# Bidirectional selective scans with group norm, then a generated-weight convolution block

A Trainium2 kernel in raw Bass, and a series of changes to it. Each change is traced through the code, then its result is given.

The scan stage runs 256 tiles, each as a forward and a reverse unit of 16 channel-state pairs. The sync engine spills `delta` and `du` to DRAM and reloads them spread over 128 partitions into a four-slot `decay` ring and five `drive` slots. The scalar engine exponentiates the decays, the vector engine scans the pairs and prepares the next unit, gpsimd forms five of the drives and multiplies states by `c_rep`, and the tensor engine projects, spreads and sums in PSUM. Counting semaphores between the five queues order everything, with waits computed from the unit and pair number. Later stages apply the group norm, build convolution weights, run two convolutions with batch statistics and add the residual.

## The inputs

The reference program's inputs, by name, type and shape:

~~~text
x: float32 [8, 64, 128, 128]
L0_conv_row_in_w: float32 [256, 64]
L0_conv_row_conv_w: float32 [128, 1, 4]
L0_conv_row_conv_b: float32 [128]
L0_conv_row_xp_w: float32 [36, 128]
L0_conv_row_dt_w: float32 [128, 4]
L0_conv_row_dt_b: float32 [128]
L0_conv_row_A_log: float32 [128, 16]
L0_conv_row_D: float32 [128]
L0_conv_row_out_w: float32 [64, 128]
L0_conv_col_in_w: float32 [256, 64]
L0_conv_col_conv_w: float32 [128, 1, 4]
L0_conv_col_conv_b: float32 [128]
L0_conv_col_xp_w: float32 [36, 128]
L0_conv_col_dt_w: float32 [128, 4]
L0_conv_col_dt_b: float32 [128]
L0_conv_col_A_log: float32 [128, 16]
L0_conv_col_D: float32 [128]
L0_conv_col_out_w: float32 [64, 128]
L0_conv_gn_w: float32 [64]
L0_conv_gn_b: float32 [64]
L1_conv_origin_weight: float32 [73728]
L1_conv_P_weight: float32 [40, 73728]
L1_conv_new_param: float32 [40]
L1_conv_bn1_gamma: float32 [64]
L1_conv_bn1_beta: float32 [64]
L1_conv_bn2_gamma: float32 [64]
L1_conv_bn2_beta: float32 [64]
~~~

## The kernel

This version passes the check below. Parts that the changes do not touch are left out, as marked.

~~~python
from contextlib import ExitStack
import concourse.bass as bass
from concourse import mybir
F32 = mybir.dt.float32
ALU = mybir.AluOpType
ACT = mybir.ActivationFunctionType
P = 128
BATCH, CH, SIDE = 8, 64, 128
DI, NS, DTR, TAPS = 128, 16, 4, 4
SEQS = 8
PX = SEQS * SIDE
HALF = 512
PAD = SIDE + 2 * (TAPS - 1)
TILES = BATCH * SIDE // SEQS
GROUPS = DI // 8
FWD, REV = 0, 1
GN_GROUPS, EPS = 4, 1e-5
KEYS = 40
KTAPS = 9
KSIZE = CH * CH * KTAPS
PAIRS = 16
QUADS = PAIRS // 2
BY_POOL = (2, 5, 8, 11, 14)
NG = len(BY_POOL)
NV = PAIRS - NG
D_RING, H_RING, R_RING = 4, 4, 8
AHEAD = 2
QUAD_DMAS, PAIR_DMAS = 4, 2
def at_least(engine, semaphore, value):
    if isinstance(value, int) and value <= 0:
        return
    engine.wait_ge(semaphore, value)
def group_of(q):
    half, r = divmod(q, 8)
    k, jp = divmod(r, 2)
    return half, k, jp
def vector_before(q):
    return sum(1 for n in range(q) if n not in BY_POOL)
def pool_before(q):
    return sum(1 for n in range(q) if n in BY_POOL)
class Step:
    def __init__(self, kind, half, pe, act):
        self.kind, self.half, self.pe, self.act = kind, half, pe, act
# ... lines 44 to 47 left out
Z = (("z", 0, 11, 12), ("z", 1, 11, 12))
OUT_0 = (("out", 0, 15, 15),)
SOFTPLUS = ((5, 0), (5, 1), (6, 2), (6, 3))
DU = (9, 10)
GATE_1, GATE_0 = 3, 13
GATHER_LAG = 5
ADD_UD = (6, 14)
def plan(d, nxt):
    n1, n2, n3 = (NEXT_1, NEXT_2, NEXT_3) if nxt else ((), (), ())
    rows = n1 + OUT_1 + n2 + Z + n3 if d == FWD else n1 + n2 + n3 + OUT_0
    return [Step(*row) for row in rows]
BEFORE = [Step(kind, half, 0, 0) for kind in ("x", "dt", "ds", "b", "c") for half in range(2)]
N_FWD, N_REV = len(plan(FWD, True)), len(plan(REV, True))
Z_TAKEN = 1 + [(s.kind, s.half) for s in plan(FWD, True)].index(("z", 1))
OUT_1_DONE = 1 + [(s.kind, s.half) for s in plan(FWD, True)].index(("out", 1))
def steps_before(i, d):
    return len(BEFORE) + (N_FWD + N_REV) * i + N_FWD * d
def scan_stage(nc, xs, rec, weights, consts, spill):
    with ExitStack() as ctx:
        def sb(name, shape, dt=F32):
            return ctx.enter_context(nc.sbuf_tensor(name, shape, dt))
        def pb(name, shape):
            return ctx.enter_context(nc.psum_tensor(name, shape, F32))
        def sem(name):
            return ctx.enter_context(nc.semaphore(name))
# ... lines 73 to 89 left out
        u = [sb(f"u{d}", [P, PX]) for d in range(2)]
        zs = sb("zs", [P, PX])
        b_rep = [sb(f"b_rep{d}", [P, PX]) for d in range(2)]
        c_rep = [sb(f"c_rep{d}", [P, PX]) for d in range(2)]
        e_abs = sb("e_abs", [P, PX])
        e_one = sb("e_one", [P, PX])
        e_log = sb("e_log", [P, PX])
        vpos = sb("vpos", [P, PX])
        delta = [sb(f"delta{d}", [P, PX]) for d in range(2)]
        du = [sb(f"du{d}", [P, PX]) for d in range(2)]
        decay = sb("decay", [P, D_RING, 2, 2 * HALF])
        drive = sb("drive", [P, NG, 2 * HALF])
        state = sb("state", [P, H_RING, 2 * HALF])
        read = sb("read", [P, R_RING, 2, HALF])
        gated = sb("gated", [P, 2, HALF])
        o_sb = sb("o_sb", [CH, 2, HALF])
        pair_ps = [pb(f"pair_ps{n}", [P, 2 * HALF]) for n in range(2)]
        y_bank = [pb(f"y_bank{n}", [P, HALF]) for n in range(2)]
        p_bank = [pb(f"p_bank{n}", [P, HALF]) for n in range(2)]
        s_load = sem("weights_loaded")
        s_prep = sem("weights_prepared")
        s_dtw = sem("dt_weights_multiplied")
        s_exp_a = sem("a_exponentiated")
        s_x = sem("x_loaded")
        s_proj = sem("projection_ready")
        s_evac = sem("projection_taken")
        s_soft = sem("softplus_parts")
        s_du = sem("du_halves")
        s_spill = sem("delta_and_du_stored")
        s_quad = [sem(f"delta_quad_loaded{m}") for m in range(D_RING)]
        s_dug = [sem(f"du_pair_loaded{g}") for g in range(NG)]
        s_decay_v = sem("decay_in_sbuf")
        s_decay_g = sem("decay_in_psum")
        s_du_b = sem("du_spread")
        s_drive_v = sem("drive_by_vector")
        s_drive_g = sem("drive_by_gpsimd")
        s_state = sem("state_ready")
        s_read = sem("read_ready")
        s_ysum = sem("y_quad_summed")
        s_ud = sem("u_times_d_added")
        s_gate = sem("gated_ready")
        s_store = sem("rec_stored")
        def seqs(ap):
            return ap.rearrange("p (s t) -> p s t", t=SIDE)
        def inner(ap, d):
            v = seqs(ap)
            return v[:, :, 1:SIDE] if d == FWD else v[:, :, 0:SIDE - 1]
        def first(ap, d):
            v = seqs(ap)
            return v[:, :, 0:1] if d == FWD else v[:, :, SIDE - 1:SIDE]
        def px(h):
            return slice(h * HALF, (h + 1) * HALF)
        def twice(ap):
            return ap.unsqueeze(1).broadcast_to([P, 2, HALF])
        def ring_quad(q):
            return (q // 2) % D_RING
        block = ctx.enter_context(nc.Block())
        def over_tiles(engine, body, tail):
            body(0, None, 0, 0)
            with engine.Fori(1, TILES - 1) as i:
                body(i, 0, 0, 0)
            body(TILES - 1, 0, 0, 1)
            body(TILES, 0, 1, 1)
            with engine.Fori(TILES + 1, 2 * TILES - 1) as i:
                body(i, 1, 1, 1)
            body(2 * TILES - 1, 1, 1, None)
            tail(2 * TILES)
        def units(i, cur, nxt):
            for d in (FWD, REV):
                yield 2 * i + d, d, cur if d == FWD else nxt, PAIRS * (2 * i + d)
        @block.sync
        def _(sp):
            def load(dst, src):
                sp.dma_start(dst, src).then_inc(s_load, 16)
            for s in range(2):
                w = weights[s]
                for half in range(2):
                    load(in_t[s][64 * half:64 * half + 64, :], w["in_t"])
                for m, pair in enumerate(((3, 2), (1, 0), (2, 3), (0, 1))):
                    for half in range(2):
                        row = w["conv_t"][pair[half]:pair[half] + 1, :]
                        load(taps[s][64 * half:64 * half + 64, m, :],
                             bass.AP(row.tensor, row.offset, [[0, 64], [1, DI]]))
                load(xp_t[s][:, :], w["xp_t"])
                load(xp_dt[s][:, :], w["xp_dt"])
                load(dt_t[s][:, :], w["dt_t"])
                load(out_t[s][:, :], w["out_t"])
                load(a_neg[s][:, :], w["a_log"])
                load(cols[s][:, :], w["cols"])
            load(sel_f[:, :], consts)
            def load_x(tile):
                x = xs[bass.ds(tile, 1)].rearrange("n c (s t) -> (n c) s t", t=SIDE)
                sp.dma_start(xt[0:64, :, 3:3 + SIDE], x).then_inc(s_x, 16)
                sp.dma_start(xt[64:128, :, 4:4 + SIDE], x).then_inc(s_x, 16)
            def group_rows(dram, half, k, j):
                return bass.AP(dram.tensor, dram.offset + (32 * j + 8 * k) * PX + half * HALF,
                               [[0, NS], [PX, 8], [1, HALF]])
            def load_quad(d, m):
                half, k, _ = group_of(2 * m)
                for j in range(4):
                    dst = decay[:, m % D_RING, j // 2, (j % 2) * HALF:(j % 2 + 1) * HALF]
                    sp.dma_start(dst, group_rows(spill["delta"][d], half, k, j)
                                 ).then_inc(s_quad[m % D_RING], 16)
            def load_drive(d, g):
                half, k, jp = group_of(BY_POOL[g])
                for b in range(2):
                    sp.dma_start(drive[:, g, b * HALF:(b + 1) * HALF],
                                 group_rows(spill["du"][d], half, k, 2 * jp + b)
                                 ).then_inc(s_dug[g], 16)
            def spill_unit(U, d, taken):
                sp.wait_ge(s_du, 2 * U + 2)
                sp.dma_start(spill["du"][d], du[d][:, :]).then_inc(s_spill, 16)
                sp.wait_ge(s_evac, taken)
                sp.dma_start(spill["delta"][d], delta[d][:, :]).then_inc(s_spill, 16)
                sp.wait_ge(s_spill, 32 * (U + 1))
            def store(tile, half, taken):
                sp.wait_ge(s_evac, taken)
                dst = rec[bass.ds(tile, 1)].rearrange("n c p -> (n c) p")
                sp.dma_start(dst[:, px(half)], o_sb[:, half, :]).then_inc(s_store, 16)
            sp.wait_ge(s_prep, 1)
            load_x(0)
            spill_unit(0, FWD, 6)
            for m in range(D_RING):
                load_quad(FWD, m)
            for g in range(NG):
                load_drive(FWD, g)
            def body(i, prev, cur, nxt):
                for U, d, w_next, pairs in units(i, cur, nxt):
                    start, steps = steps_before(i, d), plan(d, w_next is not None)
                    number = {(s.kind, s.half): start + n + 1 for n, s in enumerate(steps)}
                    def scanned(count):
                        sp.wait_ge(s_state, pairs + count)
                    for count in (2, 4, 6, 8):
                        scanned(count)
                        load_quad(d, 3 + count // 2)
                    if d == FWD and prev is not None:
                        store(i - 1, 1, number["out", 1])
                    if w_next is not None:
                        spill_unit(U + 1, 1 - d, number["ds", 1])
                        for g in range(3):
                            load_drive(1 - d, g)
                        load_quad(1 - d, 0)
                        scanned(12)
                        load_drive(1 - d, 3)
                        load_quad(1 - d, 1)
                    if d == FWD and nxt is not None:
                        sp.wait_ge(s_proj, number["z", 1])
                        load_x(i + 1)
                    if w_next is not None:
                        scanned(14)
                        load_quad(1 - d, 2)
                        scanned(15)
                        load_drive(1 - d, 4)
                        scanned(16)
                        load_quad(1 - d, 3)
                    if d == REV:
                        store(i, 0, number["out", 0])
            def tail(i):
                store(i - 1, 1, steps_before(i - 1, REV) + 2)
                sp.wait_ge(s_store, 16 * 2 * i)
            over_tiles(sp, body, tail)
        N_LOAD = 16 * (2 * 16 + 1)
        @block.tensor
        def _(pe):
            pe.wait_ge(s_load, N_LOAD)
            for s in range(2):
                nc.tensor.matmul(p_bank[s][:, 0:P], xp_dt[s][:, :], dt_t[s][:, :],
                                 start=True, stop=True).then_inc(s_dtw, 1)
            def conv(bank, s, d, h):
                offs = (3, 1) if d == FWD else (4, 6)
                for m in range(2):
                    mm = nc.tensor.matmul(p_bank[bank][:, :], taps[s][:, 2 * d + m, :],
                                          xt[:, 4 * h:4 * h + 4, offs[m]:offs[m] + SIDE],
                                          start=(m == 0), stop=(m == 1))
                mm.then_inc(s_proj, 1)
            def project(bank, lhs, rhs, rows=P):
                nc.tensor.matmul(p_bank[bank][0:rows, :], lhs, rhs, start=True,
                                 stop=True).then_inc(s_proj, 1)
            def add_parts(bank, h, parts):
                for n, part in enumerate(parts):
                    last = part is vpos
                    mm = nc.tensor.matmul(p_bank[bank][:, :], eye, part[:, px(h)],
                                          start=(part is e_one), stop=last)
                if last:
                    mm.then_inc(s_proj, 1)
# ... lines 275 to 299 left out
            def add_ud(d, h, s):
                nc.tensor.matmul(y_bank[h][:, :], d_diag[s][:, :], u[d][:, px(h)],
                                 start=False, stop=False, skip_group_check=True).then_inc(s_ud, 1)
# ... lines 303 to 315 left out
            for n, step in enumerate(BEFORE):
                if step.kind == "dt" and step.half == 0:
                    pe.wait_ge(s_evac, 2)
                fill(step, n % 2, n + 1, 0, FWD, 0)
            def body(i, prev, cur, nxt):
                for U, d, w_next, pairs in units(i, cur, nxt):
                    start, steps = steps_before(i, d), plan(d, w_next is not None)
# ... lines 323 to 358 left out
            def tail(i):
                for m in range(QUADS):
                    if 2 * m + GATHER_LAG >= PAIRS:
                        sum_quad(i - 1, 2 * i - 1, REV, m)
                at_least(pe, s_evac, steps_before(i - 1, REV))
                pe.wait_ge(s_gate, 2 * i)
                project(0, out_t[1][:, :], gated[:, 1, :], CH)
            over_tiles(pe, body, tail)
        @block.scalar
        def _(act):
# ... lines 369 to 371 left out
            def take(count, bank, kind, half, U, d, s, tile):
# ... lines 373 to 379 left out
                elif kind == "z":
                    at_least(act, s_gate, 2 * tile)
                    nc.scalar.activation(zs[:, dst], src, ACT.Silu).then_inc(s_evac, 1)
                elif kind == "b":
                    at_least(act, s_drive_v, NV * (U - 1))
                    at_least(act, s_drive_g, NG * (U - 1))
                    nc.scalar.copy(b_rep[d][:, dst], src).then_inc(s_evac, 1)
                elif kind == "c":
                    at_least(act, s_read, PAIRS * (U - 1))
                    nc.scalar.copy(c_rep[d][:, dst], src).then_inc(s_evac, 1)
                elif kind == "dt":
                    nc.scalar.activation(e_abs[:, dst], src, ACT.Abs, bias=cols[s][:, 1:2])
                    nc.scalar.activation(vpos[:, dst], src, ACT.Relu,
                                         bias=cols[s][:, 1:2]).then_inc(s_evac, 1)
                elif kind == "ds":
                    act.wait_ge(s_du, 2 * U + half + 1)
                    at_least(act, s_spill, 32 * (U - 1))
                    nc.scalar.copy(inner(delta[d][:, dst], d), inner(src, d)).then_inc(s_evac, 1)
                else:
                    at_least(act, s_store, 16 * (2 * tile + half - 1))
                    nc.scalar.copy(o_sb[:, half, :], p_bank[bank][0:CH, :]).then_inc(s_evac, 1)
            def softplus(U, part, taken):
# ... lines 402 to 406 left out
                    act.wait_ge(s_soft, 4 * U + 1)
                    nc.scalar.activation(e_one[:, :], e_abs[:, :], ACT.Identity,
                                         bias=1.0).then_inc(s_soft, 1)
                elif part == 2:
                    nc.scalar.activation(e_log[:, :], e_abs[:, :], ACT.Ln,
                                         bias=1.0).then_inc(s_soft, 1)
                else:
                    act.wait_ge(s_soft, 4 * U + 2)
                    nc.scalar.activation(e_one[:, :], e_one[:, :], ACT.Identity, scale=-1.0,
                                         bias=1.0).then_inc(s_soft, 1)
            def decay_pair(U, d, s, q, pairs):
                half, k, jp = group_of(q)
                act.wait_ge(s_quad[ring_quad(q)],
                            16 * QUAD_DMAS * (QUADS // D_RING * U + q // 2 // D_RING + 1))
                if q in BY_POOL:
                    act.wait_ge(s_state, pairs + q - 1)
                for b in range(2):
                    g = 4 * (2 * jp + b) + k
                    part = slice(b * HALF, (b + 1) * HALF)
                    src = inner(decay[:, ring_quad(q), jp, part], d)
                    dst = inner(pair_ps[q % 2][:, part], d) if q in BY_POOL else src
                    ins = nc.scalar.activation(dst, src, ACT.Exp, scale=a_neg[s][:, g:g + 1])
                if q in BY_POOL:
                    ins = nc.scalar.copy(first(pair_ps[q % 2][:, :], d),
                                         first(decay[:, ring_quad(q), jp, :], d))
                ins.then_inc(s_decay_g if q in BY_POOL else s_decay_v, 1)
            act.wait_ge(s_prep, 4)
            act.preload_act_table_set("natural_log_exp_and_others")
            for n, step in enumerate(BEFORE):
                take(n + 1, n % 2, step.kind, step.half, 0, FWD, 0, 0)
                if step.kind == "dt" and step.half == 1:
                    for part in range(4):
                        softplus(0, part, 4)
            for q in range(AHEAD):
                decay_pair(0, FWD, 0, q, 0)
            def body(i, prev, cur, nxt):
                for U, d, w_next, pairs in units(i, cur, nxt):
                    start, steps = steps_before(i, d), plan(d, w_next is not None)
                    for q in range(PAIRS):
                        ahead = q + AHEAD
                        if ahead >= PAIRS and w_next is not None:
                            decay_pair(U + 1, 1 - d, w_next, ahead - PAIRS, pairs + PAIRS)
                        elif ahead < PAIRS and ahead not in BY_POOL:
# ... lines 450 to 453 left out
                        for n, step in enumerate(steps):
# ... lines 455 to 457 left out
                            take(start + n + 1, (N_FWD * d + n) % 2, step.kind, step.half,
                                 U if own else U + 1, d if own else 1 - d, cur if own else w_next,
                                 i - 1 if step.kind == "out" and step.half else i)
                            silu = silu or step.kind in ("x", "z")
                        if silu:
                            act.preload_act_table_set("natural_log_exp_and_others")
                        for at, part in SOFTPLUS:
                            if at == q and w_next is not None:
                                softplus(U + 1, part, start + 4)
            def tail(i):
                take(steps_before(i - 1, REV) + 2, 0, "out", 1, 0, REV, 1, i - 1)
            over_tiles(act, body, tail)
        @block.vector
        def _(dve):
            nc.vector.memset(xt[:, :, :], 0.0).then_inc(s_prep, 1)
            nc.vector.memset(gated[:, 1, :], 0.0)
            for d in range(2):
                ins = nc.vector.memset(first(delta[d][:, :], d), 0.0)
            ins.then_inc(s_prep, 1)
            dve.wait_ge(s_load, N_LOAD)
            for s in range(2):
                tap = taps[s]
                w = in_t[s][:, 0:DI]
                nc.vector.tensor_tensor(tap[:, :, :], tap[:, :, :],
                                        w.unsqueeze(1).broadcast_to([P, 4, DI]), ALU.mult)
                for dst, c0 in ((to_b[s], DTR), (to_c[s], DTR + NS)):
                    nc.vector.tensor_copy(dst[:, :].rearrange("p (n r) -> p n r", r=8),
                                          xp_t[s][:, c0:c0 + NS].unsqueeze(2).broadcast_to([P, NS, 8]))
                nc.vector.tensor_scalar(d_diag[s][:, :], eye, cols[s][:, 2:3], None, ALU.mult)
                dve.wait_ge(s_dtw, s + 1)
                nc.vector.tensor_copy(to_dt[s][:, :], p_bank[s][:, 0:P])
                dve.wait_ge(s_exp_a, s + 1)
                nc.vector.tensor_scalar(a_neg[s][:, :], a_neg[s][:, :], -1.0, None,
                                        ALU.mult).then_inc(s_prep, 1)
            def make_du(U, d, h, count, bank):
                dve.wait_ge(s_proj, count)
                at_least(dve, s_du_b, NV * (U - 1))
                at_least(dve, s_spill, 32 * (U - 1))
                nc.vector.tensor_tensor(du[d][:, px(h)], p_bank[bank][:, :], u[d][:, px(h)],
                                        ALU.mult).then_inc(s_du, 1)
            def make_drive(U, d, q):
                half, _, _ = group_of(q)
                dve.wait_ge(s_du_b, NV * U + vector_before(q) + 1)
                ps = pair_ps[q % 2][:, :].rearrange("p (b x) -> p b x", b=2)
                nc.vector.tensor_tensor(ps, ps, twice(b_rep[d][:, px(half)]),
                                        ALU.mult).then_inc(s_drive_v, 1)
            def scan(U, d, q, pairs):
                _, _, jp = group_of(q)
                step = 1 if d == FWD else -1
                at_least(dve, s_read, pairs + q - H_RING + 1)
                if q in BY_POOL:
                    dve.wait_ge(s_decay_g, NG * U + pool_before(q) + 1)
                    dve.wait_ge(s_drive_g, NG * U + pool_before(q) + 1)
                    a = pair_ps[q % 2][:, ::step]
                    x = drive[:, pool_before(q), ::step]
                else:
                    dve.wait_ge(s_decay_v, NV * U + vector_before(q) + 1)
# ... lines 515 to 519 left out
            def gate(i, half, projected):
                dve.wait_ge(s_ysum, QUADS * (2 * i + 1) + 4 * half + 4)
                dve.wait_ge(s_ud, 4 * i + 3 + half)
                dve.wait_ge(s_evac, steps_before(i, FWD) + Z_TAKEN)
                at_least(dve, s_proj, projected)
                nc.vector.tensor_tensor(gated[:, half, :], y_bank[half][:, :], zs[:, px(half)],
                                        ALU.mult).then_inc(s_gate, 1)
            for h in range(2):
                make_du(0, FWD, h, 5 + h, h)
            def body(i, prev, cur, nxt):
                for U, d, w_next, pairs in units(i, cur, nxt):
                    start, steps = steps_before(i, d), plan(d, w_next is not None)
                    number = {(s.kind, s.half): n for n, s in enumerate(steps)}
                    for q in range(PAIRS):
# ... lines 534 to 538 left out
                        for h in range(2):
                            if q == DU[h] and w_next is not None:
                                n = number["ds", h]
                                make_du(U + 1, 1 - d, h, start + n + 1, (N_FWD * d + n) % 2)
                        if d == FWD and q == GATE_1 and prev is not None:
                            gate(i - 1, 1, steps_before(i - 1, FWD) + OUT_1_DONE)
                        if d == REV and q == GATE_0:
                            gate(i, 0, 0 if prev is None else steps_before(i, FWD))
            def tail(i):
                gate(i - 1, 1, steps_before(i - 1, FWD) + OUT_1_DONE)
            over_tiles(dve, body, tail)
        @block.gpsimd
        def _(pool):
            def make_drive(U, d, q, taken):
                half, _, _ = group_of(q)
                pool.wait_ge(s_evac, taken)
                pool.wait_ge(s_dug[pool_before(q)], 16 * PAIR_DMAS * (U + 1))
                x = drive[:, pool_before(q), :].rearrange("p (b x) -> p b x", b=2)
                nc.gpsimd.tensor_tensor(x, x, twice(b_rep[d][:, px(half)]),
                                        ALU.mult).then_inc(s_drive_g, 1)
            make_drive(0, FWD, BY_POOL[0], 8)
            def body(i, prev, cur, nxt):
                for U, d, w_next, pairs in units(i, cur, nxt):
                    start, steps = steps_before(i, d), plan(d, w_next is not None)
                    number = {(s.kind, s.half): start + n + 1 for n, s in enumerate(steps)}
                    for q in range(PAIRS):
                        half, _, jp = group_of(q)
                        pool.wait_ge(s_state, pairs + q + 1)
                        if q == 0:
                            pool.wait_ge(s_evac, start if d == REV or prev is None else start - 1)
                        at_least(pool, s_ysum, QUADS * U + q // 2 - R_RING // 2 + 1)
                        nc.gpsimd.tensor_tensor(read[:, q % R_RING],
                                                state[:, q % H_RING, :].rearrange("p (b x) -> p b x", b=2),
                                                twice(c_rep[d][:, px(half)]),
                                                ALU.mult).then_inc(s_read, 1)
                        if q % 3 == 0 and q + 5 < PAIRS:
                            make_drive(U, d, q + 5, start if d == REV or prev is None else start - 1)
                        elif q == 12 and w_next is not None:
                            make_drive(U + 1, 1 - d, BY_POOL[0], number["b", 1])
            over_tiles(pool, body, lambda i: None)
def both_halves(dram_image):
    v = dram_image.rearrange("n c (h p) -> h (n c) p", h=2)
    return v[0], v[1]
def norm_stage(nc, xs, rec, x2, gn, consts):
    with ExitStack() as ctx:
        def sb(name, shape, dt=F32):
            return ctx.enter_context(nc.sbuf_tensor(name, shape, dt))
        def sem(name):
            return ctx.enter_context(nc.semaphore(name))
        HP = SIDE * SIDE // 2
# ... lines 589 to 603 left out
        mean_ps = ctx.enter_context(nc.psum_tensor("n_mean", [P, 2], F32))
# ... lines 605 to 615 left out
        CHAIN = 9
        block = ctx.enter_context(nc.Block())
        def over_images(engine, image):
            for b in range(BATCH):
                image(b, b % 2)
        @block.sync
        def _(sp):
            sp.dma_start(gnt[:, :], gn).then_inc(s_w, 16)
            sp.dma_start(avg[:, :], consts[:, 0:P]).then_inc(s_w, 16)
            def load(b, n):
# ... lines 626 to 632 left out
                for h in range(2):
                    dst = colp[64 * h:64 * h + 64, :].rearrange("c (t r p) -> c t r p", r=SEQS, p=64)
                    src = rec[bass.ds(TILES + b * 16, 16)].rearrange("t c (r p) -> c t r p", p=SIDE)
                    for t in range(16):
                        sp.dma_start(dst[:, t], src[:, t, :, 64 * h:64 * h + 64]).then_inc(s_col, 16)
            def store(b, n):
                sp.wait_ge(s_res, b + 1)
                for h, dst in enumerate(both_halves(x2[bass.ds(b, 1)])):
                    sp.dma_start(dst, res[n][64 * h:64 * h + 64, :]).then_inc(s_out, 16)
            load(0, 0)
            load(1, 1)
# ... lines 644 to 694 left out
        def _(pe):
            pe.wait_ge(s_w, 32)
            def image(b, n):
                pe.wait_ge(s_bn, CHAIN * b + 3)
                nc.tensor.matmul(mean_ps[:, :], avg[:, :], ms[:, :], start=True,
                                 stop=True).then_inc(s_mean, 1)
            over_images(pe, image)
        @block.scalar
        def _(act):
            def image(b, n):
                act.wait_ge(s_bn, CHAIN * b + 6)
                nc.scalar.activation(sd[:, :], nv[:, :], ACT.Sqrt).then_inc(s_sd, 1)
                act.wait_ge(s_shift, b + 1)
                nc.scalar.activation(rows[n][:, :], rows[n][:, :], ACT.Silu, bias=shift[:, n:n + 1],
                                     scale=scale[:, n:n + 1]).then_inc(s_act, 1)
            over_images(act, image)
def weight_stage(nc, p_weight, origin, new_param, consts, w_conv):
    CO = 8
    CHUNK = CO * CH * KTAPS
    CHUNKS = KSIZE // CHUNK
    with ExitStack() as ctx:
        def sb(name, shape, dt=F32):
            return ctx.enter_context(nc.sbuf_tensor(name, shape, dt))
        def sem(name):
            return ctx.enter_context(nc.semaphore(name))
# ... lines 720 to 722 left out
        made = [ctx.enter_context(nc.psum_tensor(f"w_made{n}", [P, HALF], F32)) for n in range(2)]
# ... lines 724 to 729 left out
        def over_chunks(engine, chunk):
            chunk(0, 0, 0)
            chunk(1, 1, 0)
            with engine.Fori(1, CHUNKS // 2) as i:
                for n in range(2):
                    chunk(2 * i + n, n, 0)
            with engine.Fori(CHUNKS // 2, CHUNKS) as i:
                for n in range(2):
                    chunk(2 * i + n, n, 1)
        @block.sync
        def _(sp):
            for c in range(2):
                sp.dma_start(par[0:KEYS, c:c + 1], new_param).then_inc(s_par, 16)
            sp.dma_start(par[KEYS:KEYS + 1, 0:1], consts[0:1, 2 * P:2 * P + 1]).then_inc(s_par, 16)
            sp.dma_start(par[KEYS:KEYS + 1, 1:2], new_param[KEYS - 1:KEYS, :]).then_inc(s_par, 16)
            def chunk(m, n, c):
                at_least(sp, s_made, m - 1)
                at = bass.ds(m * CHUNK, CHUNK)
                sp.dma_start(keys[n][0:KEYS, :], p_weight[:, at]).then_inc(s_keys[n], 16)
                sp.dma_start(keys[n][KEYS:KEYS + 1, :], origin[:, at]).then_inc(s_keys[n], 16)
            over_chunks(sp, chunk)
# ... lines 751 to 753 left out
            def chunk(m, n, c):
                pe.wait_ge(s_keys[n], 16 * (m - n) + 32)
                at_least(pe, s_raw, m - 1)
                k = keys[n][:, :].rearrange("k (o q i t) -> k o t q i", q=2, i=CH, t=KTAPS)
                for o in range(CO // 2):
                    for t in range(KTAPS):
                        col = o * KTAPS + t
                        mm = nc.tensor.matmul(made[n][:, col:col + 1], k[:, o, t], par[:, c:c + 1],
                                              start=True, stop=True)
                mm.then_inc(s_made, 1)
            over_chunks(pe, chunk)
        @block.vector
        def _(dve):
            for c in range(2):
                nc.vector.memset(w_conv[c][:, :, :], 0.0).then_inc(s_laid, 1)
            def chunk(m, n, c):
                dve.wait_ge(s_made, m + 1)
                nc.vector.tensor_copy(raw[:, bass.ds(m, 1), :, :].rearrange("p m o t -> p (m o t)"),
                                      made[n][:, 0:CO // 2 * KTAPS]).then_inc(s_raw, 1)
# ... lines 773 to 775 left out
            for c in range(2):
                for q in range(2):
                    src = raw[64 * q:64 * q + 64, c * CHUNKS:(c + 1) * CHUNKS].rearrange(
                        "p m o t -> p t (m o)")
                    for dy, rows, m0 in ((0, 0, 0), (1, 64, 0), (2, 0, 3)):
                        dst = w_conv[c][rows:rows + 64, m0:m0 + 3, :].rearrange(
                            "p d (o q) -> p d o q", q=2)[:, :, :, q]
                        nc.vector.tensor_copy(dst, src[:, 3 * dy:3 * dy + 3, :]).then_inc(s_laid, 1)
            dve.wait_ge(s_laid, 14)
def conv_stage(nc, tag, src, dst, w, affine, bn, consts, out_affine):
    with ExitStack() as ctx:
        def sb(name, shape, dt=F32):
            return ctx.enter_context(nc.sbuf_tensor(f"{tag}_{name}", shape, dt))
        def sem(name):
            return ctx.enter_context(nc.semaphore(f"{tag}_{name}"))
        W = SIDE + 2
        BLOCKS = 16
# ... lines 793 to 804 left out
        acc = [ctx.enter_context(nc.psum_tensor(f"{tag}_acc{n}", [P, HALF], F32)) for n in range(8)]
# ... lines 806 to 817 left out
        def over_images(engine, image):
            image(0, 0)
            image(1, 1)
            with engine.Fori(1, BATCH // 2) as i:
                image(2 * i, 0)
                image(2 * i + 1, 1)
        def body_of(n, half):
            rows = slice(1, 1 + SIDE) if half == 0 else slice(0, SIDE)
            return img[n][64 * half:64 * half + 64, rows, 1:1 + SIDE]
# ... lines 827 to 831 left out
            def load(b, n):
                at_least(sp, s_conv, BLOCKS * (b - 1))
                for half in range(2):
                    sp.dma_start(body_of(n, half),
                                 src[bass.ds(b, 1)].rearrange("n c (h w) -> (n c) h w", w=SIDE)
                                 ).then_inc(s_img[n], 16)
            def store(b):
                for q in range(4):
                    sp.wait_ge(s_copy, BLOCKS * b + 4 * q + 4)
                    sp.wait_ge(s_stat, BLOCKS * b + 4 * q + 4)
                    for h, half in enumerate(both_halves(dst[bass.ds(b, 1)])):
                        sp.dma_start(half[:, 4 * q * HALF:4 * (q + 1) * HALF],
                                     out[64 * h:64 * h + 64, q % 2, :]).then_inc(s_out[q % 2], 16)
# ... lines 845 to 855 left out
        def _(pe):
# ... lines 857 to 874 left out
            pe.wait_ge(s_chain, 3)
            nc.tensor.matmul(acc[0][:, 0:2], avg[:, :], ms[:, :], start=True, stop=True).then_inc(s_mean, 1)
        @block.scalar
        def _(act):
            def activate(b, n):
                if affine is None:
                    return
                act.wait_ge(s_img[n], 16 * (b - n) + 32)
                for half in range(2):
                    v = body_of(n, half)
                    rows = slice(64 * half, 64 * half + 64)
                    nc.scalar.activation(v, v, ACT.Relu, bias=affine[rows, 1:2],
                                         scale=affine[rows, 0:1]).then_inc(s_pre, 1)
            def image(b, n):
                for m in range(BLOCKS):
                    if m == 4:
                        later(b + 1, 1 - n)
                    act.wait_ge(s_conv, BLOCKS * b + m + 1)
                    if m % 4 == 0:
                        at_least(act, s_out[m // 4 % 2], 64 * b + 32 * (m // 8))
                    nc.scalar.copy(out[:, m // 4 % 2, (m % 4) * HALF:(m % 4 + 1) * HALF],
                                   acc[m % 8][:, :]).then_inc(s_copy, 1)
# ... lines 897 to 913 left out
            def image(b, n):
                for m in range(BLOCKS):
                    dve.wait_ge(s_copy, BLOCKS * b + m + 1)
                    nc.vector.bn_stats(stats[:, bass.ds(b * BLOCKS + m, 1), :].rearrange("p o s -> p (o s)"),
                                       out[:, m // 4 % 2, (m % 4) * HALF:(m % 4 + 1) * HALF]
                                       ).then_inc(s_stat, 1)
# ... lines 920 to 942 left out
def end_stage(nc, y2, x2, out, affine):
    with ExitStack() as ctx:
        def sem(name):
            return ctx.enter_context(nc.semaphore(name))
        HP = SIDE * SIDE // 2
        y = [ctx.enter_context(nc.sbuf_tensor(f"e_y{n}", [P, HP], F32)) for n in range(2)]
        x = [ctx.enter_context(nc.sbuf_tensor(f"e_x{n}", [P, HP], F32)) for n in range(2)]
# ... lines 950 to 954 left out
        def over_images(engine, image):
            image(0, 0)
            image(1, 1)
            with engine.Fori(1, BATCH // 2) as i:
                image(2 * i, 0)
                image(2 * i + 1, 1)
        @block.sync
        def _(sp):
            def load(b, n):
                at_least(sp, s_out, 32 * (b - 1))
                for src, dst in ((y2, y[n]), (x2, x[n])):
                    for h, half in enumerate(both_halves(src[bass.ds(b, 1)])):
                        sp.dma_start(dst[64 * h:64 * h + 64, :], half).then_inc(s_in[n], 16)
            def store(b, n):
                sp.wait_ge(s_relu, b + 1)
                for h, half in enumerate(both_halves(out[bass.ds(b, 1)])):
                    sp.dma_start(half, y[n][64 * h:64 * h + 64, :]).then_inc(s_out, 16)
# ... lines 972 to 981 left out
        def _(dve):
            def image(b, n):
                dve.wait_ge(s_in[n], 32 * (b - n) + 64)
                nc.vector.scalar_tensor_tensor(out=y[n][:, :], in0=y[n][:, :], scalar=affine[:, 0:1],
                                               in1=x[n][:, :], op0=ALU.mult, op1=ALU.add).then_inc(s_add, 1)
            over_images(dve, image)
        @block.scalar
        def _(act):
            def image(b, n):
                act.wait_ge(s_add, b + 1)
                nc.scalar.activation(y[n][:, :], y[n][:, :], ACT.Relu, bias=affine[:, 1:2]).then_inc(s_relu, 1)
            over_images(act, image)
def build(nc, a, out):
    sets = [{k: a[f"{k}_{s}"] for k in ("in_t", "conv_t", "xp_t", "xp_dt", "dt_t", "out_t", "a_log", "cols")}
            for s in ("row", "col")]
    rec = nc.dram_tensor("rec", (2 * TILES, CH, PX), F32, kind="Internal").ap()
    x2 = nc.dram_tensor("x2", (BATCH, CH, SIDE * SIDE), F32, kind="Internal").ap()
    y1 = nc.dram_tensor("y1", (BATCH, CH, SIDE * SIDE), F32, kind="Internal").ap()
    y2 = nc.dram_tensor("y2", (BATCH, CH, SIDE * SIDE), F32, kind="Internal").ap()
    spill = {k: [nc.dram_tensor(f"{k}_spread{d}", (P, PX), F32, kind="Internal").ap() for d in range(2)]
             for k in ("delta", "du")}
    scan_stage(nc, a["xs"], rec, sets, a["select"], spill)
    norm_stage(nc, a["xs"], rec, x2, a["gn"], a["average"])
    with ExitStack() as ctx:
        w_conv = [ctx.enter_context(nc.sbuf_tensor(f"w_conv{c}", [P, 6, CH], F32)) for c in range(2)]
        affine = [ctx.enter_context(nc.sbuf_tensor(f"affine{c}", [P, 2], F32)) for c in range(2)]
# ... lines 1008 to 1011 left out
def kernel(**inputs):
# ... lines 1013 to 1015 left out
    def arr(name):
        return np.asarray(inputs[name])
    def tiles_of(x):
        return x.reshape(BATCH, CH, SIDE // SEQS, SEQS, SIDE).transpose(0, 2, 1, 3, 4).reshape(-1, CH, PX)
    x = arr("x")
    arrays = {"xs": np.concatenate([tiles_of(x), tiles_of(x.transpose(0, 1, 3, 2))])}
    for s in ("row", "col"):
        w = {k: arr(f"L0_conv_{s}_{k}") for k in
             ("in_w", "conv_w", "conv_b", "xp_w", "dt_w", "dt_b", "A_log", "D", "out_w")}
        arrays[f"in_t_{s}"] = w["in_w"].T
        arrays[f"conv_t_{s}"] = w["conv_w"][:, 0, :].T
        arrays[f"xp_t_{s}"] = w["xp_w"].T
        arrays[f"xp_dt_{s}"] = w["xp_w"][:DTR]
        arrays[f"dt_t_{s}"] = w["dt_w"].T
        arrays[f"out_t_{s}"] = w["out_w"].T
        arrays[f"a_log_{s}"] = w["A_log"].reshape(GROUPS, 8, NS).transpose(2, 1, 0).reshape(P, GROUPS)
        arrays[f"cols_{s}"] = np.stack([w["conv_b"], w["dt_b"], w["D"]], 1)
    twice = lambda p, q: np.concatenate([np.stack([arr(p), arr(q)], 1)] * 2)
    arrays["gn"] = twice("L0_conv_gn_w", "L0_conv_gn_b")
    arrays["bn1"] = twice("L1_conv_bn1_gamma", "L1_conv_bn1_beta")
    arrays["bn2"] = twice("L1_conv_bn2_gamma", "L1_conv_bn2_beta")
    arrays["p_weight"] = arr("L1_conv_P_weight")
    arrays["origin"] = arr("L1_conv_origin_weight")[None, :]
    arrays["new_param"] = arr("L1_conv_new_param")[:, None]
    select = np.zeros((P, 6 * P), np.float32)
    select[:, 5 * P:] = np.eye(P)
    for k in range(4):
        for r in range(8):
            for n in range(NS):
                for j in range(4):
                    select[32 * j + 8 * k + r, P * k + 8 * n + r] = 1
                select[8 * n + r, 4 * P + 32 * k + 8 * k + r] = 1
    arrays["select"] = select
    average = np.zeros((P, 2 * P + 1), np.float32)
    ch = np.arange(P) % CH
    per = CH // GN_GROUPS
    average[:, 0:P] = (ch[:, None] // per == ch[None, :] // per) / (2.0 * per)
    average[:, P:2 * P] = (ch[:, None] == ch[None, :]) / 2.0
    average[:, 2 * P] = 1
    arrays["average"] = average
    nc = bacc.Bacc("TRN2", target_bir_lowering=False, num_devices=1)
    arrays = {f"in_{k}": np.ascontiguousarray(v) for k, v in arrays.items()}
    aps = {k[3:]: nc.dram_tensor(k, v.shape, F32, kind="ExternalInput").ap() for k, v in arrays.items()}
    out = nc.dram_tensor("out", (BATCH, CH, SIDE * SIDE), F32, kind="ExternalOutput").ap()
    build(nc, aps, out)
    r = run_bass_kernel_spmd(nc, [arrays], core_ids=[0])
    return r.results[0]["out"].reshape(BATCH, CH, SIDE, SIDE)
~~~

## The check

Each version is built for the chip and then run in the instruction-level simulator with its race detector on. The run must end, and the outputs must be finite and agree with the reference within bounds. A version can fail by a data race (a PSUM bank conflict among them), a semaphore race, a deadlock, NaN or inf, wrong values, a read of memory that it has not written, or a refusal by the build. The simulator fills memory that was never written with NaN and refuses most reads of bytes that still belong to an earlier tile.

## Change 1, to the kernel above

~~~diff
--- before.py
+++ after.py
@@ -226,15 +226,18 @@
                         store(i - 1, 1, number["out", 1])
                     if w_next is not None:
                         spill_unit(U + 1, 1 - d, number["ds", 1])
+                        scanned(9)
                         for g in range(3):
                             load_drive(1 - d, g)
+                        scanned(10)
                         load_quad(1 - d, 0)
                         scanned(12)
                         load_drive(1 - d, 3)
                         load_quad(1 - d, 1)
-                    if d == FWD and nxt is not None:
+                    if d == FWD:
                         sp.wait_ge(s_proj, number["z", 1])
-                        load_x(i + 1)
+                        if nxt is not None:
+                            load_x(i + 1)
                     if w_next is not None:
                         scanned(14)
                         load_quad(1 - d, 2)
~~~

The change makes the sync engine wait on `s_state` for 9 and then 10 scanned pairs before the next unit's first `load_drive` and `load_quad` calls, and keeps its `s_proj` wait in the last tile too. Two things are to be checked: whether `s_state` can reach the new counts without the loads queued behind them, and whether `s_proj` reaches `number["z", 1]` in the last tile.

When SP reaches `scanned(9)`, it has issued quads 4 to 7 of the unit behind counts 2, 4, 6 and 8. Quads 0 to 3 and all five `drive` slots of the unit were issued in the unit before, or ahead of the loop for unit 0. The quad and drive loads that follow the new waits in this unit all belong to direction `1 - d`, and `load_x` serves the next tile. Moreover, `spill_unit(U + 1, ...)` has waited for `s_du` at 2U + 4, which `make_du` raises at `q == DU[h]` = 10 of the vector engine's loop over pairs. The Trainium skill's page "PSUM — Partial Sum Buffer" calls that queue strict FIFO, so pairs 0 to 9 are scanned and `s_state` stands at `pairs + 10` or more. Both waits are already met.

In the last tile `nxt` is None, but `units` yields `cur` as `w_next` for FWD. `plan(FWD, True)` therefore still contains `Z`, and the tensor engine runs `("z", 1, 11, 12)` at slot 11, raising `s_proj` once per step. Within the forward unit only quads 2 and 3 and `drive` slot 4 of the reverse unit stand behind the wait, and this projection does not read them. The count is reached.

Verdict: it passes the check.

Result: the version passed the check.

## Change 2, on top of change 1

~~~diff
--- before.py
+++ after.py
@@ -25,7 +25,7 @@
 NV = PAIRS - NG
 D_RING, H_RING, R_RING = 4, 4, 8
 AHEAD = 2
-QUAD_DMAS, PAIR_DMAS = 4, 2
+QUAD_DMAS, PAIR_DMAS = 8, 8
 def at_least(engine, semaphore, value):
     if isinstance(value, int) and value <= 0:
         return
@@ -181,20 +181,22 @@
                 x = xs[bass.ds(tile, 1)].rearrange("n c (s t) -> (n c) s t", t=SIDE)
                 sp.dma_start(xt[0:64, :, 3:3 + SIDE], x).then_inc(s_x, 16)
                 sp.dma_start(xt[64:128, :, 4:4 + SIDE], x).then_inc(s_x, 16)
-            def group_rows(dram, half, k, j):
-                return bass.AP(dram.tensor, dram.offset + (32 * j + 8 * k) * PX + half * HALF,
-                               [[0, NS], [PX, 8], [1, HALF]])
+            def rows_of(dram, half, k, r, j, n):
+                return bass.AP(dram.tensor, dram.offset + (32 * j + 8 * k + r) * PX + half * HALF,
+                               [[0, NS], [32 * PX, n], [1, HALF]])
             def load_quad(d, m):
                 half, k, _ = group_of(2 * m)
-                for j in range(4):
-                    dst = decay[:, m % D_RING, j // 2, (j % 2) * HALF:(j % 2 + 1) * HALF]
-                    sp.dma_start(dst, group_rows(spill["delta"][d], half, k, j)
+                for r in range(8):
+                    dst = decay[NS * r:NS * (r + 1), m % D_RING].rearrange(
+                        "p a (b x) -> p (a b) x", b=2)
+                    sp.dma_start(dst, rows_of(spill["delta"][d], half, k, r, 0, 4)
                                  ).then_inc(s_quad[m % D_RING], 16)
             def load_drive(d, g):
                 half, k, jp = group_of(BY_POOL[g])
-                for b in range(2):
-                    sp.dma_start(drive[:, g, b * HALF:(b + 1) * HALF],
-                                 group_rows(spill["du"][d], half, k, 2 * jp + b)
+                for r in range(8):
+                    dst = drive[NS * r:NS * (r + 1), g, :].rearrange(
+                        "p (b x) -> p b x", b=2)
+                    sp.dma_start(dst, rows_of(spill["du"][d], half, k, r, 2 * jp, 2)
                                  ).then_inc(s_dug[g], 16)
             def spill_unit(U, d, taken):
                 sp.wait_ge(s_du, 2 * U + 2)
@@ -226,10 +228,8 @@
                         store(i - 1, 1, number["out", 1])
                     if w_next is not None:
                         spill_unit(U + 1, 1 - d, number["ds", 1])
-                        scanned(9)
                         for g in range(3):
                             load_drive(1 - d, g)
-                        scanned(10)
                         load_quad(1 - d, 0)
                         scanned(12)
                         load_drive(1 - d, 3)
@@ -484,8 +484,8 @@
                 nc.vector.tensor_tensor(tap[:, :, :], tap[:, :, :],
                                         w.unsqueeze(1).broadcast_to([P, 4, DI]), ALU.mult)
                 for dst, c0 in ((to_b[s], DTR), (to_c[s], DTR + NS)):
-                    nc.vector.tensor_copy(dst[:, :].rearrange("p (n r) -> p n r", r=8),
-                                          xp_t[s][:, c0:c0 + NS].unsqueeze(2).broadcast_to([P, NS, 8]))
+                    nc.vector.tensor_copy(dst[:, :].rearrange("p (r n) -> p r n", n=NS),
+                                          xp_t[s][:, c0:c0 + NS].unsqueeze(1).broadcast_to([P, 8, NS]))
                 nc.vector.tensor_scalar(d_diag[s][:, :], eye, cols[s][:, 2:3], None, ALU.mult)
                 dve.wait_ge(s_dtw, s + 1)
                 nc.vector.tensor_copy(to_dt[s][:, :], p_bank[s][:, 0:P])
@@ -1031,7 +1031,7 @@
         arrays[f"xp_dt_{s}"] = w["xp_w"][:DTR]
         arrays[f"dt_t_{s}"] = w["dt_w"].T
         arrays[f"out_t_{s}"] = w["out_w"].T
-        arrays[f"a_log_{s}"] = w["A_log"].reshape(GROUPS, 8, NS).transpose(2, 1, 0).reshape(P, GROUPS)
+        arrays[f"a_log_{s}"] = w["A_log"].reshape(GROUPS, 8, NS).transpose(1, 2, 0).reshape(P, GROUPS)
         arrays[f"cols_{s}"] = np.stack([w["conv_b"], w["dt_b"], w["D"]], 1)
     twice = lambda p, q: np.concatenate([np.stack([arr(p), arr(q)], 1)] * 2)
     arrays["gn"] = twice("L0_conv_gn_w", "L0_conv_gn_b")
@@ -1046,8 +1046,8 @@
         for r in range(8):
             for n in range(NS):
                 for j in range(4):
-                    select[32 * j + 8 * k + r, P * k + 8 * n + r] = 1
-                select[8 * n + r, 4 * P + 32 * k + 8 * k + r] = 1
+                    select[32 * j + 8 * k + r, P * k + NS * r + n] = 1
+                select[NS * r + n, 4 * P + 32 * k + 8 * k + r] = 1
     arrays["select"] = select
     average = np.zeros((P, 2 * P + 1), np.float32)
     ch = np.arange(P) % CH
~~~

The change splits each `decay` and `drive` load into eight 16-partition DMAs, reorders partitions so the channel index is outermost, and drops two `scanned` waits. Two things are to be checked: whether `decay`, `drive`, `to_b`, `to_c`, `a_log` and `select` all use one partition order, and whether the `drive` and `decay` slots reloaded after `spill_unit` have been scanned by then.

DMA `r` writes partitions 16r to 16r + 15 from rows 32j + 8k + r, with step 0 over the 16, so partition 16r + n carries channel r and state n. The merged index `(a b)` is j, as `decay_pair` reads it with `g = 4 * (2 * jp + b) + k`. `transpose(1, 2, 0)` puts A for channel r, state n at row 16r + n. `select` uses `NS * r + n` for spreading and summing, and `to_b` and `to_c` get `xp_t` column c0 + n at column 16r + n. All share one order. Eight DMAs of 16 give 128, which is `16 * QUAD_DMAS`.

After `spill_unit`, `drive` slots 0, 1 and 2 last held pairs 2, 5 and 8, and `decay` slot 0 held quad 4, pairs 8 and 9. `scanned(8)` covers pairs 2 and 5. For 8 and 9, `spill_unit(U + 1, ...)` waits for `s_du` at 2U + 4, raised by `make_du` at `q` = 10 of the vector loop. That queue is FIFO, so the scans of pairs 0 to 9 are finished and every reloaded slot is free.

Verdict: it passes the check.

Result: the version passed the check.

## Change 3, on top of change 2

~~~diff
--- before.py
+++ after.py
@@ -116,8 +116,8 @@
         s_soft = sem("softplus_parts")
         s_du = sem("du_halves")
         s_spill = sem("delta_and_du_stored")
-        s_quad = [sem(f"delta_quad_loaded{m}") for m in range(D_RING)]
-        s_dug = [sem(f"du_pair_loaded{g}") for g in range(NG)]
+        s_quad = sem("delta_quads_loaded")
+        s_dug = sem("du_pairs_loaded")
         s_decay_v = sem("decay_in_sbuf")
         s_decay_g = sem("decay_in_psum")
         s_du_b = sem("du_spread")
@@ -190,15 +190,17 @@
                     dst = decay[NS * r:NS * (r + 1), m % D_RING].rearrange(
                         "p a (b x) -> p (a b) x", b=2)
                     sp.dma_start(dst, rows_of(spill["delta"][d], half, k, r, 0, 4)
-                                 ).then_inc(s_quad[m % D_RING], 16)
+                                 ).then_inc(s_quad, 16)
             def load_drive(d, g):
                 half, k, jp = group_of(BY_POOL[g])
                 for r in range(8):
                     dst = drive[NS * r:NS * (r + 1), g, :].rearrange(
                         "p (b x) -> p b x", b=2)
                     sp.dma_start(dst, rows_of(spill["du"][d], half, k, r, 2 * jp, 2)
-                                 ).then_inc(s_dug[g], 16)
+                                 ).then_inc(s_dug, 16)
             def spill_unit(U, d, taken):
+                at_least(sp, s_quad, 16 * QUAD_DMAS * QUADS * (U - 1))
+                at_least(sp, s_dug, 16 * PAIR_DMAS * NG * (U - 1))
                 sp.wait_ge(s_du, 2 * U + 2)
                 sp.dma_start(spill["du"][d], du[d][:, :]).then_inc(s_spill, 16)
                 sp.wait_ge(s_evac, taken)
@@ -228,8 +230,10 @@
                         store(i - 1, 1, number["out", 1])
                     if w_next is not None:
                         spill_unit(U + 1, 1 - d, number["ds", 1])
+                        scanned(9)
                         for g in range(3):
                             load_drive(1 - d, g)
+                        scanned(10)
                         load_quad(1 - d, 0)
                         scanned(12)
                         load_drive(1 - d, 3)
@@ -419,8 +423,7 @@
                                          bias=1.0).then_inc(s_soft, 1)
             def decay_pair(U, d, s, q, pairs):
                 half, k, jp = group_of(q)
-                act.wait_ge(s_quad[ring_quad(q)],
-                            16 * QUAD_DMAS * (QUADS // D_RING * U + q // 2 // D_RING + 1))
+                act.wait_ge(s_quad, 16 * QUAD_DMAS * (QUADS * U + q // 2 + 1))
                 if q in BY_POOL:
                     act.wait_ge(s_state, pairs + q - 1)
                 for b in range(2):
@@ -555,7 +558,7 @@
             def make_drive(U, d, q, taken):
                 half, _, _ = group_of(q)
                 pool.wait_ge(s_evac, taken)
-                pool.wait_ge(s_dug[pool_before(q)], 16 * PAIR_DMAS * (U + 1))
+                pool.wait_ge(s_dug, 16 * PAIR_DMAS * (NG * U + pool_before(q) + 1))
                 x = drive[:, pool_before(q), :].rearrange("p (b x) -> p b x", b=2)
                 nc.gpsimd.tensor_tensor(x, x, twice(b_rep[d][:, px(half)]),
                                         ALU.mult).then_inc(s_drive_g, 1)
~~~

The change merges the `s_quad` and `s_dug` semaphores into one each with running totals, adds waits on both in `spill_unit`, and adds two `scanned` waits. Two things are to be checked: whether the totals awaited in `decay_pair` and `make_drive` imply that their own loads have landed, and whether the `spill_unit` waits count exactly the loads that must finish before `spill` is overwritten.

`s_quad` now counts every quad. The four `load_quad(FWD, m)` calls ahead of the loop put 32 DMAs in flight, worth 512. Activation's first `decay_pair` waits for 16 * 8 * 1 = 128. Nothing ties those 128 to quad 0: DMAs issued one after another need not finish in that order, and increments of quad 1 fill the count while a DMA of quad 0 is outstanding. `ACT.Exp` may then read `decay` slot 0 before all its partitions are written. On `pool`, `make_drive` waits for 128 of 640 in `s_dug` in the same way, but the drive loads are issued behind the quads, so the quad wait is met first.

For unit U, `spill_unit` awaits 1024 * (U - 1) and 640 * (U - 1), the totals of units 0 to U - 2, whose last unit read the same `spill` rows. The numbers are right, yet all eight quads and five pairs of unit U - 1 are issued by then and add to the same semaphores. These waits first have a positive value at U = 2, and `at_least` skips them earlier. The semaphore race at start-up comes first.

Verdict: it fails with a semaphore race.

Result: the version failed with a semaphore race.

~~~text
SemaphoreRace: Activation (I-3482) waits for semaphore $110 delta_quads_loaded >= 128, which can be met by SP (I-93) (incremented it to 16), SP (I-94) (incremented it to 32), SP (I-95) (incremented it to 48), SP (I-96) (incremented it to 64), SP (I-97) (incremented it to 80), SP (I-98) (incremented it to 96), SP (I-99) (incremented it to 112), SP (I-100) (incremented it to 128) and also by SP (I-99) (incremented it to 112), SP (I-100) (incremented it to 128), SP (I-101) (incremented it to 144), SP (I-102) (incremented it to 160), SP (I-103) (incremented it to 176), SP (I-104) (incremented it to 192), SP (I-105) (incremented it to 208), SP (I-106) (incremented it to 224): on hardware the wait may pass after either.
~~~

## Change 4, on top of change 2

~~~diff
--- before.py
+++ after.py
@@ -25,7 +25,7 @@
 NV = PAIRS - NG
 D_RING, H_RING, R_RING = 4, 4, 8
 AHEAD = 2
-QUAD_DMAS, PAIR_DMAS = 8, 8
+QUAD_DMAS, PAIR_DMAS = 4, 2
 def at_least(engine, semaphore, value):
     if isinstance(value, int) and value <= 0:
         return
@@ -234,10 +234,9 @@
                         scanned(12)
                         load_drive(1 - d, 3)
                         load_quad(1 - d, 1)
-                    if d == FWD:
+                    if d == FWD and nxt is not None:
                         sp.wait_ge(s_proj, number["z", 1])
-                        if nxt is not None:
-                            load_x(i + 1)
+                        load_x(i + 1)
                     if w_next is not None:
                         scanned(14)
                         load_quad(1 - d, 2)
~~~

The change sets `QUAD_DMAS` and `PAIR_DMAS` to 4 and 2, leaving the loops in `load_quad` and `load_drive` as they are, and skips the last tile's `s_proj` wait. Two things are to be checked: whether the `s_quad` value awaited in `decay_pair` covers every DMA of the quad, and whether the `s_dug` value awaited in `make_drive` covers every DMA of the pair.

`load_quad` still loops `for r in range(8)`, and each DMA adds 16 to `s_quad[m % D_RING]`, so quad 0 is complete at 128. With `QUAD_DMAS` at 4, Activation's first `decay_pair` waits for 16 * 4 * (0 + 0 + 1) = 64. Any four of the eight DMAs can supply that, and so can partial increments of all eight: the Trainium skill's page "DMA: Bandwidth & Descriptors" says the engines of a DMA post their increments independently. Each DMA fills its own 16 partitions of `decay` slot 0, so up to 64 of 128 partitions may be missing when `ACT.Exp` reads pair 0's half of the slot on every partition. Quad 4, the slot's next load, would be awaited at 128, a value that quad 0 reaches alone. This is a semaphore race and a real one on a chip.

`load_drive` also issues eight DMAs, 128 on `s_dug[g]`, while `make_drive` on `pool` waits for 16 * 2 * 1 = 32. That is the worth of two of the eight. That is a second fault of the same kind, but SP issues the 32 quad DMAs ahead of the first `load_drive`, so the quad wait is met first.

Verdict: it fails with a semaphore race.

Result: the version failed with a semaphore race.

~~~text
SemaphoreRace: Activation (I-3407) waits for semaphore $110 delta_quad_loaded0 >= 64, which can be met by SP (I-93) (incremented it to 16), SP (I-94) (incremented it to 32), SP (I-95) (incremented it to 48), SP (I-96) (incremented it to 64) and also by SP (I-97) (incremented it to 80), SP (I-98) (incremented it to 96), SP (I-99) (incremented it to 112), SP (I-100) (incremented it to 128): on hardware the wait may pass after either.
~~~
